# A change to a kernel

A Trainium2 kernel in Tile for eight cores. Each change is traced through the code before it is run; then its result is given, and at the end why.

## The inputs

From the reference program:

~~~python
kernel_name = 'mk_xattn_ffn_d1_seqx_r4_953d0d'
~~~

The reference program's inputs, by name, type and shape, before any split over the cores:

~~~text
x: bfloat16 [16, 256, 256]
fside_BxSxS_0: bfloat16 [16, 256, 256]
ctx_1024: bfloat16 [16, 256, 256]
L0_xattn_Wq: bfloat16 [256, 256]
L0_xattn_bq: bfloat16 [256]
L0_xattn_Wk: bfloat16 [256, 256]
L0_xattn_bk: bfloat16 [256]
L0_xattn_Wv: bfloat16 [256, 256]
L0_xattn_bv: bfloat16 [256]
L0_xattn_Wp: bfloat16 [256, 256]
L0_xattn_bp: bfloat16 [256]
L0_ffn_w_router: bfloat16 [256, 8]
L0_ffn_w_gating: bfloat16 [256, 8]
L0_ffn_w_gate: bfloat16 [8, 256, 1024]
L0_ffn_w_up: bfloat16 [8, 256, 1024]
L0_ffn_w_down: bfloat16 [8, 1024, 256]
~~~

## The kernel

This version passes the check below.

~~~python
import ml_dtypes
import numpy as np
import concourse.bass as bass
from concourse import mybir
BF = mybir.dt.bfloat16
F32 = mybir.dt.float32
ACT = mybir.ActivationFunctionType
ALU = mybir.AluOpType
AX = mybir.AxisListType
ENG = mybir.EngineType
NB = 2
NE = 8
C = 256
FF = 1024
def input_shard_spec():
    s = (("core_a", "core_b", "hbm"), None, None)
    return {"x": s, "fside_BxSxS_0": s, "ctx_1024": s}
def kernel(tc, ins, outs):
    nc = tc.nc
    x, fs, cx = ins["x"], ins["fside_BxSxS_0"], ins["ctx_1024"]
    out = outs[0]
    const_np = np.zeros((128, 132), np.float32)
    const_np[:, 0:128] = np.eye(128)
    for j in range(4):
        const_np[32 * j + 16, 128 + j] = 1.0
    const_dr = nc.inline_tensor(const_np.astype(ml_dtypes.bfloat16), name="const_tab")
    with (
        tc.sbuf_pool(name="const", bufs=1) as cp,
        tc.sbuf_pool(name="wts", bufs=1) as wp,
        tc.sbuf_pool(name="acts", bufs=2) as ap,
        tc.sbuf_pool(name="pt", bufs=2) as ptp,
        tc.sbuf_pool(name="work", bufs=3) as kp,
        tc.sbuf_pool(name="hp", bufs=3) as hp,
        tc.psum_pool(name="ps_bk", bufs=6) as ps_bk,
        tc.psum_pool(name="ps_m", bufs=1) as ps_m,
        tc.psum_pool(name="ps_o", bufs=1) as ps_o,
        tc.manual_schedule(engines={ENG.PE, ENG.Activation, ENG.DVE}),
    ):
        def bank(shape, dt=F32):
            return ps_bk.tile(shape, dt, name="bk")
        xin, fin, cin = [], [], []
        for b in range(NB):
            xin.append(ap.tile([128, 2, C], BF, name="xin"))
            fin.append(ap.tile([128, 2, C], BF, name="fin"))
            cin.append(ap.tile([128, 2, C], BF, name="cin"))
        const = cp.tile([128, 132], BF, name="const")
        ident, sel4 = const[:, 0:128], const[:, 128:132]
        def ldx(eng, dst, src, b):
            eng.dma_start(out=dst[:], in_=src[b].rearrange("(p t) c -> p t c", t=2))
        wraw = {n: cp.tile([128, 2, C], BF, name="raw" + n) for n in ("Wk", "Wq", "Wv")}
        def ldw(eng, n):
            eng.dma_start(out=wraw[n][:], in_=ins["L0_xattn_" + n][:, :].rearrange("(p k) n -> p k n", k=2))
        brow = cp.tile([1, 2, C], BF, name="brow")
        bvB = cp.tile([128, C], BF, name="bvB")
        ldx(nc.sync, xin[0], x, 0)
        ldx(nc.scalar, fin[0], fs, 0)
        nc.sync.dma_start(out=const[:], in_=const_dr[:, :])
        ldw(nc.scalar, "Wk")
        ldw(nc.sync, "Wq")
        nc.sync.dma_start(out=brow[:, 1, :], in_=ins["L0_xattn_bk"][:].unsqueeze(0))
        nc.sync.dma_start(out=brow[:, 0, :], in_=ins["L0_xattn_bq"][:].unsqueeze(0))
        ldx(nc.sync, cin[0], cx, 0)
        ldw(nc.sync, "Wv")
        nc.sync.dma_start(out=bvB[:], in_=ins["L0_xattn_bv"][:].unsqueeze(0).broadcast_to([128, C]))
        ldx(nc.sync, xin[1], x, 1)
        ldx(nc.sync, fin[1], fs, 1)
        ldx(nc.sync, cin[1], cx, 1)
        wg, wu, wd = [], [], []
        for e in range(NE):
            g = wp.tile([128, 2, FF], BF, name=f"wg{e}")
            u = wp.tile([128, 2, FF], BF, name=f"wu{e}")
            d = wp.tile([128, 8, C], BF, name=f"wd{e}")
            nc.sync.dma_start(out=g[:], in_=ins["L0_ffn_w_gate"][e].rearrange("(p k) f -> p k f", k=2))
            nc.sync.dma_start(out=u[:], in_=ins["L0_ffn_w_up"][e].rearrange("(p k) f -> p k f", k=2))
            nc.sync.dma_start(out=d[:], in_=ins["L0_ffn_w_down"][e].rearrange("(t p) n -> p t n", p=128))
            wg.append(g); wu.append(u); wd.append(d)
        def zero(eng, t):
            eng.memset(t.bitcast(F32), 0.0)
        one1 = cp.tile([1, 1], BF, name="one1")
        bpad = cp.tile([1, 2, 4, 4, 32], BF, name="bpad")
        mhalf = cp.tile([128, 2], F32, name="mhalf")
        wpad = {n: cp.tile([128, 2, 16, 32], BF, name="pad" + n) for n in ("Wk", "Wq")}
        VA = [ap.tile([128, 4, 16, 32], BF, name="va") for _ in range(NB)]
        wpp = cp.tile([128, 4, C], BF, name="wpp")
        wrt = cp.tile([128, 2, 16], BF, name="wrt")
        sums = cp.tile([128, 4, 4, 4], F32, name="sums")
        nc.gpsimd.memset(mhalf[:], -0.5)
        zero(nc.gpsimd, wpad["Wk"][:])
        zero(nc.gpsimd, VA[0][:, 2:4])
        nc.gpsimd.memset(VA[0][:, :, :, 16:17], 1.0)
        zero(nc.gpsimd, VA[0][:, 0:2])
        nc.gpsimd.memset(VA[0][:, 0:2, :, 16:17], 1.0)
        zero(nc.gpsimd, wpp[:])
        nc.vector.memset(one1[:], 1.0)
        zero(nc.vector, wpad["Wq"][:])
        zero(nc.vector, bpad[:])
        nc.vector.memset(bpad[:, 1, :, :, 16:17], 1.0)
        wpv = ins["L0_xattn_Wp"][:, :].rearrange("(g j d) n -> j d g n", g=4, j=4)
        for j in range(4):
            nc.gpsimd.dma_start(out=wpp[32 * j:32 * j + 16, :, :], in_=wpv[j])
        nc.gpsimd.dma_start(out=wpp[16:17, 0, :], in_=ins["L0_xattn_bp"][:].unsqueeze(0))
        nc.gpsimd.dma_start(out=wrt[:, :, 0:8], in_=ins["L0_ffn_w_router"][:, :].rearrange("(p k) n -> p k n", k=2))
        nc.gpsimd.dma_start(out=wrt[:, :, 8:16], in_=ins["L0_ffn_w_gating"][:, :].rearrange("(p k) n -> p k n", k=2))
        def heads(ap2):
            return ap2.rearrange("p (h d) -> p h d", d=16)
        def pr(ap3):
            return ap3.rearrange("p j r -> p (j r)")
        def cp_eng(eng, o, i):
            if eng is nc.scalar:
                eng.copy(o, i)
            else:
                eng.tensor_copy(o, i)
        def addbias(eng, o, i, col):
            if eng is nc.scalar:
                eng.activation(o, i, ACT.Identity, bias=bcol[:, col:col + 1])
            else:
                eng.tensor_scalar(o, i, bcol[:, col:col + 1], None, op0=ALU.add)
        bcol = cp.tile([128, 8], F32, name="bcol")
        def bias_cols():
            bps = ps_o.tile([128, 8], F32, name="po")
            for i in (1, 0):
                nc.vector.tensor_copy(bpad[:, i, :, :, 0:16], brow[:, i, :].rearrange("p (g j d) -> p g j d", g=4, j=4))
                for g in range(4):
                    nc.tensor.matmul(bps[:, i * 4 + g:i * 4 + g + 1], lhsT=pr(bpad[:, i, g, :, :]),
                                     rhs=one1[:], start=True, stop=True)
            nc.vector.tensor_copy(bcol[:], bps[:])
        def ln_a(src, n):
            st = kp.tile([128, 2, 6], F32, name="ln_st")
            mv = kp.tile([128, 2, 2], F32, name="ln_mv")
            rs = kp.tile([128, 2], F32, name="ln_rs")
            for t in range(n):
                nc.vector.bn_stats(st[:, t, :], src[:, t, :])
                nc.vector.bn_aggr(mv[:, t, :], st[:, t, :])
            nc.vector.tensor_scalar(rs[:, 0:n], mv[:, 0:n, 1], 1e-5, None, op0=ALU.add)
            nc.gpsimd.tensor_tensor(rs[:, 0:n], rs[:, 0:n], mhalf[:, 0:n], op=ALU.pow)
            return mv, rs
        def ln_b(dst, src, n, mv, rs):
            for t in range(n):
                nc.vector.tensor_scalar(dst[:, t, :], src[:, t, :], mv[:, t, 0:1], rs[:, t:t + 1],
                                        op0=ALU.subtract, op1=ALU.mult)
        def tr_in(src, n, tp):
            for k in range(2):
                for t in range(n):
                    nc.tensor.transpose(tp[:, k, t * 128:(t + 1) * 128],
                                        src[:, t, :].rearrange("p (c k) -> p k c", k=2)[:, k, :], ident)
        QT, KT = {}, {}
        class Prep:
            def __init__(self, b):
                self.b = b
                QT[b] = ap.tile([128, 4, 256], BF, name="qt")
                KT[b] = ap.tile([128, 4, 512], BF, name="kt")
            def f_t(self, eng):
                self.fT = ap.tile([128, 2, 256], BF, name="fT")
                tp = bank([128, 2, 256], BF)
                tr_in(fin[self.b], 2, tp)
                cp_eng(eng, self.fT[:], tp[:])
            def ln1(self):
                self.st = ln_a(xin[self.b], 2)
            def ln2(self):
                self.x1 = ap.tile([128, 2, C], BF, name="x1")
                ln_b(self.x1, xin[self.b], 2, *self.st)
            def x_t(self, eng):
                self.xT = ap.tile([128, 2, 256], BF, name="x1T")
                tp = bank([128, 2, 256], BF)
                tr_in(self.x1, 2, tp)
                cp_eng(eng, self.xT[:], tp[:])
            def ctx_v(self, eng):
                for t in range(2):
                    cp_eng(eng, VA[self.b][:, 2 + t, :, 0:16], heads(cin[self.b][:, t, :]))
            def ctx_k(self, gp, eng):
                tp = bank([128, 2, 2, 128], BF)
                for i in range(2):
                    for t in range(2):
                        nc.tensor.transpose(tp[:, i, t, :], pr(VA[self.b][:, 2 + t, 4 * (gp + i):4 * (gp + i) + 4, :]), ident)
                cp_eng(eng, KT[self.b][:, gp:gp + 2, 256:512], tp[:].rearrange("p g t q -> p g (t q)"))
            def proj(self, which, g, eng):
                w, src, dst, col = (("Wk", self.fT, KT[self.b][:, g, 0:256], 4 + g) if which == "k" else
                                    ("Wq", self.xT, QT[self.b][:, g, :], g))
                p = bank([128, 256])
                for k in range(2):
                    nc.tensor.matmul(p[:], lhsT=pr(wpad[w][:, k, 4 * g:4 * g + 4, :]), rhs=src[:, k, :],
                                     start=(k == 0), stop=(k == 1))
                addbias(eng, dst, p[:], col)
            def v(self, t):
                pv = bank([128, C])
                for k in range(2):
                    nc.tensor.matmul(pv[:], lhsT=self.fT[:, k, t * 128:(t + 1) * 128], rhs=wraw["Wv"][:, k, :],
                                     start=(k == 0), stop=(k == 1))
                nc.vector.tensor_tensor(VA[self.b][:, t, :, 0:16], heads(pv[:]), heads(bvB[:]), op=ALU.add)
        class Unit:
            def __init__(self, b, t):
                self.b, self.t, self.u = b, t, 2 * b + t
                self.ts = slice(t * 128, (t + 1) * 128)
                self.on = ap.tile([128, 4, 128], BF, name="on")
                self.pt, self.osb, self.rc = {}, {}, {}
            def scores(self, g):
                qt, kt = QT[self.b], KT[self.b]
                s = [bank([128, 512]) for _ in range(4)]
                for kk in range(4):
                    for j in range(4):
                        r = slice(32 * j, 32 * j + 32)
                        nc.tensor.matmul(s[j][:, kk * 128:(kk + 1) * 128], lhsT=kt[r, g, kk * 128:(kk + 1) * 128],
                                         rhs=qt[r, g, self.ts], start=True, stop=True)
                self.pt[g] = ptp.tile([128, 4, 4, 128], BF, name="pt")
                self.s = s
            def exp(self, g, j):
                nc.scalar.activation(self.pt[g][:, j, :, :].rearrange("p k q -> p (k q)"), self.s[j][:], ACT.Exp, scale=0.25)
            def pv(self, g, eng):
                po = ps_m.tile([128, 128], F32, name="pm")
                for kk in range(4):
                    for j in range(4):
                        nc.tensor.matmul(po[32 * j:32 * j + 32, :], lhsT=VA[self.b][:, kk, 4 * g + j, :],
                                         rhs=self.pt[g][:, j, kk, :], start=(kk == 0), stop=(kk == 3))
                self.osb[g] = kp.tile([128, 128], BF, name="osb")
                cp_eng(eng, self.osb[g][:], po[:])
            def nrm1(self, g):
                sm = ps_m.tile([128, 4], F32, name="pm")
                nc.tensor.matmul(sm[:], lhsT=self.osb[g][:], rhs=sel4, start=True, stop=True)
                rc4 = kp.tile([128, 4], F32, name="rc4")
                rc = kp.tile([128, 4, 32], BF, name="rc")
                nc.vector.reciprocal(rc4[:], sm[:])
                nc.vector.tensor_copy(rc[:], rc4[:].unsqueeze(2).broadcast_to([128, 4, 32]))
                nc.vector.tensor_copy(sums[:, self.u, g, :], sm[:])
                self.rc[g] = rc
            def nrm2(self, g):
                bc = ps_m.tile([128, 128], F32, name="pm")
                nc.tensor.matmul(bc[:], lhsT=pr(self.rc[g][:]), rhs=ident, start=True, stop=True)
                nc.vector.tensor_tensor(self.on[:, g, :], self.osb[g][:], bc[:], op=ALU.mult)
            def oproj(self):
                self.xr = hp.tile([128, 1, C], F32, name="xr")
                pp = ps_m.tile([128, C], F32, name="pm")
                for g in range(4):
                    nc.tensor.matmul(pp[:], lhsT=self.on[:, g, :], rhs=wpp[:, g, :], start=(g == 0), stop=(g == 3))
                nc.vector.tensor_tensor(self.xr[:, 0, :], pp[:], xin[self.b][:, self.t, :], op=ALU.add)
                self.st = ln_a(self.xr, 1)
            def ln2(self):
                self.x2 = kp.tile([128, 1, C], BF, name="x2")
                ln_b(self.x2, self.xr, 1, *self.st)
            def x2t(self):
                self.xnT = hp.tile([128, 2, 128], BF, name="xnT")
                tp = ps_m.tile([128, 2, 128], BF, name="pm")
                tr_in(self.x2, 1, tp)
                nc.vector.tensor_copy(self.xnT[:], tp[:])
            def router1(self):
                lg = ps_m.tile([128, 16], F32, name="pm")
                for k in range(2):
                    nc.tensor.matmul(lg[:], lhsT=self.xnT[:, k, :], rhs=wrt[:, k, :], start=(k == 0), stop=(k == 1))
                self.cw = hp.tile([128, 8], F32, name="cw")
                self.l4 = kp.tile([128, 2, 8], F32, name="l4")
                m4 = kp.tile([128, 2], F32, name="m4")
                lgv = lg[:].rearrange("p (r e) -> p r e", r=2)
                nc.vector.tensor_reduce(m4[:], lgv, axis=AX.X, op=ALU.max)
                nc.vector.tensor_tensor(self.l4[:], lgv, m4[:].unsqueeze(2).broadcast_to([128, 2, 8]), op=ALU.subtract)
                nc.scalar.activation(self.l4[:, 0, :], self.l4[:, 0, :], ACT.Exp)
                nc.scalar.activation(self.l4[:, 1, :], self.l4[:, 1, :], ACT.Exp, scale=10.0)
            def router2(self, half):
                l4, cw = self.l4, self.cw
                s4 = kp.tile([128, 2], F32, name="s4")
                s2 = kp.tile([128, 1], F32, name="s2")
                nc.vector.tensor_reduce(s4[:], l4[:], axis=AX.X, op=ALU.add)
                nc.vector.reciprocal(s4[:], s4[:])
                nc.vector.tensor_tensor(l4[:], l4[:], s4[:].unsqueeze(2).broadcast_to([128, 2, 8]), op=ALU.mult)
                nc.vector.tensor_tensor(cw[:], l4[:, 0, :], l4[:, 1, :], op=ALU.mult)
                nc.vector.tensor_reduce(s2[:], cw[:], axis=AX.X, op=ALU.add)
                nc.vector.tensor_scalar(s2[:], s2[:], 1e-9, None, op0=ALU.add)
                nc.vector.reciprocal(s2[:], s2[:])
                if half:
                    nc.vector.tensor_scalar(cw[:], cw[:], s2[:], 0.5, op0=ALU.mult, op1=ALU.mult)
                else:
                    nc.vector.tensor_scalar(cw[:], cw[:], s2[:], None, op0=ALU.mult)
        fq = []
        late = []
        def down(un, e, h, f0, n):
            if f0 == 0:
                un.po = ps_o.tile([128, C], F32, name="po")
            for f in range(f0, f0 + n):
                nc.tensor.matmul(un.po[:], lhsT=h[:, f, :], rhs=wd[e][:, f, :], start=(f == 0), stop=(f == 7))
            if f0 + n == 8:
                late.append(lambda: finish(un, e, un.po))
        def finish(un, e, po):
            dst = un.fo[:] if e == NE - 1 else un.xr[:, 0, :]
            nc.vector.scalar_tensor_tensor(dst, in0=po[:], scalar=un.cw[:, e:e + 1], in1=un.xr[:, 0, :],
                                           op0=ALU.mult, op1=ALU.add)
            if e == NE - 1:
                send(un)
        def send(un):
            every = ap.tile([128, 8, C], BF, name="every")
            with tc.collective(replica_groups=[list(range(8))], shared_outs=[every[:]], sems=1) as cc:
                (recv,) = cc.sems
                cc.remote_dma_broadcast_einops(every[:], un.fo[:], remote_sem=recv, repeat="R p f -> S p R f")
                cc.wait_inc(recv, 16, acquire=[every[:]])
            ov = out[:, :, :].rearrange("(r b) (p t) c -> b t p r c", b=2, t=2)
            nc.sync.dma_start(out=ov[un.b, un.t], in_=every[:])
        def ffn(un, use_tanh, slots):
            xnT = un.xnT
            un.fo = hp.tile([128, C], BF, name="fo")
            step = 0
            for e in range(NE):
                h = hp.tile([128, 8, 128], BF, name="h")
                for f in range(0, 8, 2):
                    pg = bank([128, 2, 256])
                    for i, w in enumerate((wg[e], wu[e])):
                        for ff in range(2):
                            for k in range(2):
                                nc.tensor.matmul(pg[:, i, ff * 128:(ff + 1) * 128],
                                                 lhsT=w[:, k, (f + ff) * 128:(f + ff + 1) * 128], rhs=xnT[:, k, :],
                                                 start=(k == 0), stop=(k == 1))
                    hv = h[:, f:f + 2, :].rearrange("p f q -> p (f q)")
                    if use_tanh:
                        th = kp.tile([128, 256], F32, name="th")
                        nc.scalar.activation(th[:], pg[:, 0, :], ACT.Tanh, scale=0.5)
                        tg = kp.tile([128, 256], BF, name="tg")
                        nc.vector.scalar_tensor_tensor(tg[:], in0=th[:], scalar=1.0, in1=pg[:, 0, :], op0=ALU.add, op1=ALU.mult)
                        if step % 2 == 0:
                            us = kp.tile([128, 256], BF, name="us")
                            nc.scalar.copy(us[:], pg[:, 1, :])
                            nc.gpsimd.tensor_tensor(hv, tg[:], us[:], op=ALU.mult)
                        else:
                            nc.vector.tensor_tensor(hv, tg[:], pg[:, 1, :], op=ALU.mult)
                    else:
                        sg = kp.tile([128, 256], BF, name="sg")
                        nc.scalar.activation(sg[:], pg[:, 0, :], ACT.Silu)
                        nc.vector.tensor_tensor(hv, sg[:], pg[:, 1, :], op=ALU.mult)
                    while late:
                        late.pop(0)()
                    for fn in slots.get(step, ()):
                        fn()
                    if fq and f == 0:
                        down(*fq[0], 0, 4)
                    if fq and f == 2:
                        down(*fq.pop(0), 4, 4)
                    step += 1
                fq.append((un, e, h))
        def flush():
            while fq:
                down(*fq.pop(0), 0, 8)
            while late:
                late.pop(0)()
        def unit_slots(un, slots, half, base=0, period=7):
            def at(s, fn):
                slots.setdefault(s, []).append(fn)
            for g in range(4):
                s0 = base + period * g
                at(s0, lambda g=g: un.scores(g))
                for j in range(4):
                    at(s0 + j // 2, lambda g=g, j=j: un.exp(g, j))
                at(s0 + 4, lambda g=g: un.pv(g, nc.vector))
                at(s0 + 5, lambda g=g: un.nrm1(g))
                at(s0 + 6, lambda g=g: un.nrm2(g))
            e = base + 3 * period + 7
            at(e, un.oproj)
            at(e + 2, un.ln2)
            at(e + 3, un.x2t)
            at(e + 4, un.router1)
            at(e + 5, lambda: un.router2(half))
        p0 = Prep(0)
        for k in range(2):
            nc.gpsimd.tensor_copy(wpad["Wk"][:, k, :, 0:16], heads(wraw["Wk"][:, k, :]))
        p0.ln1()
        p0.f_t(nc.scalar)
        bias_cols()
        for k in range(2):
            nc.vector.tensor_copy(wpad["Wq"][:, k, :, 0:16], heads(wraw["Wq"][:, k, :]))
        p0.ln2()
        p0.x_t(nc.vector)
        p0.ctx_v(nc.vector)
        p0.proj("k", 0, nc.scalar)
        p0.proj("q", 0, nc.vector)
        p0.ctx_k(0, nc.scalar)
        u0 = Unit(0, 0)
        p0.proj("k", 1, nc.scalar)
        p0.proj("q", 1, nc.vector)
        u0.scores(0)
        for j in range(4):
            u0.exp(0, j)
        p0.v(0)
        p0.v(1)
        p0.ctx_k(2, nc.vector)
        for g in (2, 3):
            p0.proj("k", g, nc.vector)
            p0.proj("q", g, nc.vector)
        zero(nc.gpsimd, VA[1][:])
        nc.gpsimd.memset(VA[1][:, :, :, 16:17], 1.0)
        p1 = Prep(1)
        for g in range(1, 4):
            u0.scores(g)
            for j in range(4):
                u0.exp(g, j)
            u0.pv(g - 1, nc.vector)
            u0.nrm1(g - 1)
            u0.nrm2(g - 1)
            if g == 1:
                p1.ln1()
                p1.f_t(nc.vector)
            elif g == 2:
                p1.ln2()
                p1.ctx_v(nc.vector)
            else:
                p1.x_t(nc.vector)
        u0.pv(3, nc.vector)
        u0.nrm1(3)
        u0.nrm2(3)
        u0.oproj()
        u0.ln2()
        u0.x2t()
        u0.router1()
        u0.router2(True)
        u1, u2, u3 = Unit(0, 1), Unit(1, 0), Unit(1, 1)
        s0, s1, s2 = {}, {}, {}
        unit_slots(u1, s0, True, 0, 5)
        todo = [lambda: p1.ctx_k(0, nc.scalar), lambda: p1.ctx_k(2, nc.scalar), lambda: p1.v(0), lambda: p1.v(1)]
        for g in range(4):
            todo.append(lambda g=g: p1.proj("k", g, nc.scalar))
            todo.append(lambda g=g: p1.proj("q", g, nc.vector))
        for i, fn in enumerate(todo):
            s0.setdefault(3 + 2 * i, []).append(fn)
        ffn(u0, True, s0)
        unit_slots(u2, s1, True, 0, 5)
        ffn(u1, True, s1)
        unit_slots(u3, s2, False, 0, 5)
        ffn(u2, True, s2)
        ffn(u3, False, {})
        flush()
~~~

## The check

Each version is built for the chip and then run in the instruction-level simulator with its race detector on. The run must end, and the outputs must be finite and agree with the reference within bounds. A version can fail by a data race, a semaphore race, a deadlock, NaN or inf, wrong values, a read of memory that it has not written, or a refusal by the build. The simulator fills memory that was never written with NaN and refuses most reads of bytes that still belong to an earlier tile. Tile gives a tile its slot at its first write; tiles of one tag take their slots in the order in which the code first writes them, while other ready work may be reordered; a deadlock over slots is found when the kernel is built.

## Change 1, to the kernel above

~~~diff
--- before.py
+++ after.py
@@ -12,6 +12,7 @@
 NE = 8
 C = 256
 FF = 1024
+SUM_LO, SUM_HI = 1e-12, 1e12
 def input_shard_spec():
     s = (("core_a", "core_b", "hbm"), None, None)
     return {"x": s, "fside_BxSxS_0": s, "ctx_1024": s}
@@ -92,6 +93,8 @@
         nc.gpsimd.memset(VA[0][:, 0:2, :, 16:17], 1.0)
         zero(nc.gpsimd, wpp[:])
         nc.vector.memset(one1[:], 1.0)
+        ones = cp.tile([128, 128], BF, name="ones")
+        nc.vector.memset(ones[:], 1.0)
         zero(nc.vector, wpad["Wq"][:])
         zero(nc.vector, bpad[:])
         nc.vector.memset(bpad[:, 1, :, :, 16:17], 1.0)
@@ -205,6 +208,18 @@
                 self.s = s
             def exp(self, g, j):
                 nc.scalar.activation(self.pt[g][:, j, :, :].rearrange("p k q -> p (k q)"), self.s[j][:], ACT.Exp, scale=0.25)
+            def maxsub(self, g):
+                qt, kt = QT[self.b], KT[self.b]
+                mx = kp.tile([128, 4, 32], BF, name="rc")
+                nc.vector.memset(mx[:], 0.0)
+                for j in range(4):
+                    r = slice(32 * j, 32 * j + 32)
+                    s = bank([128, 512])
+                    nc.tensor.matmul(s[:], lhsT=qt[r, g, self.ts], rhs=kt[r, g, :], start=True, stop=True)
+                    nc.vector.tensor_reduce(mx[:, j, 16:17], s[:], axis=AX.X, op=ALU.max, negate=True)
+                mt = ps_m.tile([128, 128], F32, name="pm")
+                nc.tensor.matmul(mt[:], lhsT=pr(mx[:]), rhs=ident, start=True, stop=True)
+                nc.vector.tensor_tensor(qt[:, g, self.ts], qt[:, g, self.ts], mt[:], op=ALU.add)
             def pv(self, g, eng):
                 po = ps_m.tile([128, 128], F32, name="pm")
                 for kk in range(4):
@@ -353,6 +368,27 @@
             at(e + 3, un.x2t)
             at(e + 4, un.router1)
             at(e + 5, lambda: un.router2(half))
+        def check_sums():
+            ok = kp.tile([128, 64], F32, name="okt")
+            okb = kp.tile([128, 4], BF, name="okb")
+            every = kp.tile([128, 8, 4], BF, name="okev")
+            sv = sums[:].rearrange("p u g j -> p (u g j)")
+            okr = kp.tile([128, 2], F32, name="okr")
+            nc.vector.tensor_scalar(ok[:], sv, SUM_LO, None, op0=ALU.is_ge)
+            nc.vector.scalar_tensor_tensor(ok[:], in0=sv, scalar=SUM_HI, in1=ok[:], op0=ALU.is_le, op1=ALU.mult)
+            nc.vector.tensor_reduce(okr[:, 0:1], ok[:], axis=AX.X, op=ALU.min)
+            nc.vector.tensor_copy(okb[:], okr[:, 0:1].broadcast_to([128, 4]))
+            cnt = ps_m.tile([128, 4], F32, name="pm")
+            nc.tensor.matmul(cnt[:], lhsT=ones[:], rhs=okb[:], start=True, stop=True)
+            nc.vector.tensor_scalar(okb[:], cnt[:], 127.5, None, op0=ALU.is_lt)
+            with tc.collective(replica_groups=[list(range(8))], shared_outs=[every[:]], sems=1) as cc:
+                (recv,) = cc.sems
+                cc.remote_dma_broadcast_einops(every[:], okb[:], remote_sem=recv, repeat="R p f -> S p R f")
+                cc.wait_inc(recv, 16, acquire=[every[:]])
+            nc.vector.tensor_reduce(okr[:, 1:2], every[:, :, 0], axis=AX.X, op=ALU.max)
+            flag = cp.tile([1, 1], mybir.dt.int32, name="flag")
+            nc.vector.tensor_copy(flag[:], okr[0:1, 1:2])
+            return nc.values_load(flag[:], min_val=0, max_val=1)
         p0 = Prep(0)
         for k in range(2):
             nc.gpsimd.tensor_copy(wpad["Wk"][:, k, :, 0:16], heads(wraw["Wk"][:, k, :]))
@@ -419,5 +455,23 @@
         ffn(u1, True, s1)
         unit_slots(u3, s2, False, 0, 5)
         ffn(u2, True, s2)
+        bad = check_sums()
         ffn(u3, False, {})
         flush()
+        with tc.If(bad > 0):
+            for un in (u0, u1, u2, u3):
+                for g in range(4):
+                    un.maxsub(g)
+                    un.scores(g)
+                    for j in range(4):
+                        un.exp(g, j)
+                    un.pv(g, nc.vector)
+                    un.nrm1(g)
+                    un.nrm2(g)
+                un.oproj()
+                un.ln2()
+                un.x2t()
+                un.router1()
+                un.router2(True)
+                ffn(un, True, {})
+                flush()
~~~

### Trace

1. The hunks in order.
   - Constants `SUM_LO, SUM_HI` are added.
   - Tile `ones` [128,128] BF (pool `cp`) is added with a DVE memset.
   - `maxsub` is added. It uses tag `rc` (`kp`, 3 slots), four `bk` banks, one `pm` bank, and rewrites `qt[:, g, self.ts]`.
   - `check_sums` is added. It uses new `kp` tags `okt`, `okb`, `okev`, `okr`, a `pm` bank, one collective with one semaphore, and `flag` in `cp`.
   - At the tail, `bad = check_sums()` comes before `ffn(u3, False, {})`. After `flush()`, `tc.If(bad > 0)` reruns attention, router and FFN for `u0, u1, u2, u3`, touching every tile those methods reach through `un`.

2. `ones`: who writes it before `cnt` reads it? `nc.vector.memset(ones[:], 1.0)` runs in the setup and covers [128,128]. The read `lhsT=ones[:]` comes much later. Closed.

3. `sums`: are all 64 columns written before `sv` is read? `nrm1` writes `sums[:, self.u, g, :]` with u = 2b+t, so 0 to 3. Unit u0 writes in the prologue, and u1, u2, u3 write in the slots of `ffn(u0)`, `ffn(u1)`, `ffn(u2)`. With base 0 and period 5, `nrm1` falls on steps 5, 10, 15, 20. `ffn` runs 32 steps (0 to 31), and the last slot is e+5 = 3*5+7+5 = 27. All four units have written 4x4 columns before `check_sums`. Closed.

4. `check_sums` operands. `ok` [128,64] F32 matches `sv` [128,64]. `okr[:, 0:1]` broadcasts to `okb` [128,4]. `cnt` contracts 128 partitions of 0/1 values in fp32, giving 128 when all rows are good, and `is_lt 127.5` turns that to 0. The second write of `okb` follows the matmul's read of it, a dependency on the same tile. The broadcast sends [128,4] to `every` [128,8,4], and `cc.wait_inc(recv, 16, acquire=[every[:]])` precedes the reduce. `okr[:, 1:2]` is written before `flag` reads it. GpSimd touches no PSUM here. Every core gets the same maximum, so all cores would take the same branch. Nothing fails here.

5. `maxsub` arithmetic. `bpad[:, 1, :, :, 16:17]` is 1, so the `x`-side K has 1 in row 32j+16; the context half gets it from the ones in `VA[..., 16:17]` through the transpose. Q's row 16 is 0. `mx` is zeroed, and column 16 of each j takes the negated maximum over 512 keys. The product with `ident` gives `mt[32j+16, q]` = -max, and the DVE add puts it into `qt` with one PSUM input. Each score matmul fills one bank (512 fp32) with 32 contraction rows. The four row tiles write four different `bk` tiles, as the Trainium skill requires for row tiles. The maximum is a selection, not a sum, so the bf16 output accumulates nothing. Closed.

6. Space: `ones` takes 256 B, `okt` 3*256 B, and the rest is small, about 1.3 KiB in all. The weights take 8*12 KiB = 96 KiB and `acts` about 43 KiB; the others are around 47 KiB. The sum is near 187 KiB, below the roughly 208 KiB usable. PSUM keeps 6+1+1 = 8 banks. Closed.

7. Which older tiles does the If block touch again? Going through the methods:
   - `QT`, `KT`, `VA`, `xin`: two tiles each (b = 0, 1) in `ap` with `bufs=2`. Lengthened lives fit.
   - `pt`, `osb`, `rc`, `xr`, `x2`, `xnT`, `cw`, `l4`, `fo`, `h`: each method calls `tile()` again, so the rerun uses new tiles.
   - `on`: created only in `Unit.__init__`, `self.on = ap.tile([128, 4, 128], BF, name="on")`. The rerun creates no `Unit`. `nrm2` writes `self.on[:, g, :]` and `oproj` reads it, so the rerun writes and reads the original tile of each unit.

8. `on` has one tag in a pool of `bufs=2`, and four tiles exist: u0, u1, u2, u3. Can the slots be shared? In first-write order:
   - u0.on: first write in the prologue, `u0.nrm2(0)`; slot 0.
   - u1.on: first write at step 6 of `ffn(u0)` (period 5: s0+6 = 6); slot 1.
   - u2.on: first write at step 6 of `ffn(u1)`; needs a slot released by u0.on or u1.on.
   - u3.on: first write at step 6 of `ffn(u2)`; needs another.

   Before the change u0.on's last access was `u0.oproj()` in the prologue and u1.on's was at step 22 of `ffn(u0)`, both before step 6 of `ffn(u1)`. Two slots sufficed.

9. Now the release of a tile depends on all its accessors. The last accessor of u0.on is `un.oproj()` inside `tc.If`, and likewise for u1.on. Could the write of u2.on be put after those? Its writer is `nc.vector.tensor_tensor(self.on[:, g, :], ...)` on DVE, and `manual_schedule` covers `ENG.DVE` and `ENG.PE`, so code order holds there. The If comes after `ffn(u1)`, `ffn(u2)`, `check_sums()`, `ffn(u3)` and `flush()`. The write of u2.on must wait for u0.on or u1.on to be released, and that release needs DVE and PE work of the If, queued behind the same write.

10. Does the branch being untaken at run time help? The slots are assigned when the kernel is built, and the accesses in the If body are traced whatever the value of `bad`. The condition itself depends on `sums`, for which u2's and u3's `nrm1` are needed, so the block cannot be moved forward either. The cycle stands: u2.on's first write, slot, release of u0.on or u1.on, If body, u2.on's first write.

11. Remaining: the rerun's second `send` per unit takes a fresh `every` in `ap`, released after its store, and `po` is new in `down`. These add nothing earlier than the cycle.

12. Forecast: four live `on` tiles against two slots is certain on every schedule and is met at build time, before any value or race question arises. A slot deadlock is expected.

Verdict before the run: it deadlocks (chance of passing: 5 in 100).

### Result

The version deadlocked.

~~~text
concourse.bass_interp.DeadlockException: Deadlock detected!
Tile on_616 (needed by I-1698, InstTensorTensor from kernel.py::243) is waiting for a slot of tag 'on' (without tag= or offset=, a tile's tag is its name) of pool 'acts' (bufs=2); all of that tag's slots are held by on_287, on_615.
Tile pm_1751 (needed by I-1752, InstMatmult from kernel.py::227) is waiting for a slot of tag 'pm' (without tag= or offset=, a tile's tag is its name) of pool 'ps_m' (bufs=1); all of that tag's slots are held by pm_1696.
If the tiles on a line above must be live at the same time, raise bufs= for their tag or give some of them another tag.
Core 0, ins I-1713, InstTensorScalarPtr from kernel.py::328 deadlocked waiting for instruction I-1698, InstTensorTensor from kernel.py::243 to start in instruction I-1713
Core 0, ins I-1714, InstTensorTensor from kernel.py::334 deadlocked waiting for instruction I-1713, InstTensorScalarPtr from kernel.py::328 to complete in instruction I-1714
Core 0, ins I-1728, InstTensorScalarPtr from kernel.py::328 deadlocked waiting for instruction I-1713, InstTensorScalarPtr from kernel.py::328 to start in instruction I-1728
Core 0, ins I-1728, InstTensorScalarPtr from kernel.py::328 deadlocked waiting for instruction I-1714, InstTensorTensor from kernel.py::334 to start in instruction I-1728
Core 0, ins I-1730, InstTensorCopy from kernel.py::331 deadlocked waiting for instruction I-1728, InstTensorScalarPtr from kernel.py::328 to complete in instruction I-1730
Core 0, ins I-1731, InstTensorTensor from kernel.py::332 deadlocked waiting for instruction I-1728, InstTensorScalarPtr from kernel.py::328 to complete in instruction I-1731
Core 0, ins I-1731, InstTensorTensor from kernel.py::332 deadlocked waiting for instruction I-1730, InstTensorCopy from kernel.py::331 to complete in instruction I-1731
[cut]
~~~

## Trying a fix

Steps 7 to 10 found it: on_616, wanted by I-1698 at line 243 in `nrm2`, cannot get either of `acts`'s two slots, held by on_287 and on_615. The repair must end each first-pass `on` at `oproj`; allocating at `nrm2(0)` does so without another slot.

~~~diff
--- before.py
+++ after.py
@@ -195,5 +195,4 @@
                 self.b, self.t, self.u = b, t, 2 * b + t
                 self.ts = slice(t * 128, (t + 1) * 128)
-                self.on = ap.tile([128, 4, 128], BF, name="on")
                 self.pt, self.osb, self.rc = {}, {}, {}
             def scores(self, g):
@@ -239,4 +238,6 @@
                 self.rc[g] = rc
             def nrm2(self, g):
+                if g == 0:
+                    self.on = ap.tile([128, 4, 128], BF, name="on")
                 bc = ps_m.tile([128, 128], F32, name="pm")
                 nc.tensor.matmul(bc[:], lhsT=pr(self.rc[g][:]), rhs=ident, start=True, stop=True)
~~~

Each pass now has its own `on`, fully written by four `nrm2` calls and last read by `oproj`, so two slots suffice and no first-pass tile of that tag reaches the If. SBUF stays near 185 KiB. The `pm` wait should vanish too, since it likely stood behind the same DVE write. The remaining risk is a fault that the deadlock hid: the collectives inside the If, or the loaded flag. Chance of passing: 80 in 100.

The patched version passed the check.

The pass confirms that two `acts` slots suffice once `nrm2(0)` allocates `on`, and that the build accepts the collectives in the If and the loaded flag; the patched version was not run on a chip. The patch cures the fault for the check and gives up no part of the change. Both hunks serve one move and were run only together. Whether any run took the arm is not printed, so the rerun's values stay unproven. The try's "must" is too strong: as the message says, more slots or another tag for some of the `on` tiles would also remove that wait; neither was run.

## Why change 1 failed

The deciding rule is that a slot comes free only after all accessors of its tile, the traced accesses of an If body included, whether or not the arm is taken. It comes from the way the build places tiles, together with the slot count of the pool. Before the change each `on` ended at its own `oproj`, ahead of the first write of the tile that needed its slot, and that order protected the two slots.

On a chip. The build stops while the instructions are being ordered, so no program exists and nothing reaches a chip.

The trace in hindsight. The forecast was right. One wording in step 5 is false: it calls the projected half of K the `x`-side, but `proj("k", ...)` reads `self.fT`, which `f_t` makes from `fin`; the row of ones that the step argues from still holds. Steps 8 and 9 decided it, and the patched version, which takes the rerun off the first-pass `on` tiles at the same slot count, bears out the tie between them. The recounted steps hold: `nrm2` at 6, `oproj` at 3*5+7 = 22, last slot 27 of steps 0 to 31. Step 6 rests on rounded space figures. The passing run settles, for its inputs in the simulator, the doubts closed on `sums` and the `check_sums` collective. For `maxsub`, which is called only inside the arm, it settles that the build accepts it; the arithmetic of step 5 rests on the trace.

To carry over. When a late block uses tiles made before it, for instance in a constructor, count for each tag how many tiles stay live up to the block against `bufs`, and see whether a later tile's first write must come before the block, by the code order of an engine or because the block needs its result.
